# A change to a kernel

A Trainium2 kernel in Tile for eight cores. Each change is traced through the code before it is run; then its result is given, and at the end why.

## The inputs

From the reference program:

~~~python
kernel_name = 'mk_adaln_d1_jaxref_r4_c97d4c'
~~~

The reference program's inputs, by name, type and shape, before any split over the cores:

~~~text
L0_attn_x: bfloat16 [2, 2048, 256]
L0_attn_rms_mix_w: bfloat16 [256]
L0_attn_rms_ffn_w: bfloat16 [256]
L0_attn_Wg: bfloat16 [256, 256]
L0_attn_bg: bfloat16 [256]
L0_attn_Wv: bfloat16 [256, 256]
L0_attn_bv: bfloat16 [256]
L0_attn_Wd: bfloat16 [256, 256]
L0_attn_bd: bfloat16 [256]
L0_attn_W_gate: bfloat16 [768, 256]
L0_attn_W_up: bfloat16 [768, 256]
L0_attn_W_out: bfloat16 [256, 768]
L0_ffn_router_w: bfloat16 [256, 8]
L0_ffn_w1: bfloat16 [8, 256, 704]
L0_ffn_v1: bfloat16 [8, 256, 704]
L0_ffn_w2: bfloat16 [8, 704, 256]
L0_ffn_bias: bfloat16 [256]
L0_c: bfloat16 [2, 256]
L0_wmod: bfloat16 [256, 1536]
~~~

## The kernel

This version passes the check below.

~~~python
import numpy as np
from concourse import bass, mybir
from concourse.libnrt import ArmIdentity, get_dma_mask_from_physical
F32 = mybir.dt.float32
BF = mybir.dt.bfloat16
A = mybir.AluOpType
AF = mybir.ActivationFunctionType
ET = mybir.EngineType
X = mybir.AxisListType.X
G8 = [list(range(8))]
C = 160
R = C - 128
def input_shard_spec():
    return {"L0_attn_x": ("core_a", ("core_b", "hbm"), None), "L0_c": ("core_a", None)}
def kernel(tc, ins, outs):
    nc = tc.nc
    pid = nc.partition_id()
    onehot = np.zeros((8, 8), np.float32)
    for r in range(8):
        if r % 4:
            onehot[r, r - 1] = 1.0
    onehot_d = nc.inline_tensor(onehot, name="carry_onehot")
    with tc.sbuf_pool(name="sb", bufs=1) as sb, tc.psum_pool(name="ps", bufs=1) as ps, \
            tc.tile_pool(name="dram", bufs=1, space=bass.MemoryType.DRAM) as dram, \
            tc.manual_schedule(engines={ET.PE, ET.Activation, ET.DVE}):
        body(tc, nc, ins, outs, pid, onehot_d, sb, ps, dram)
def body(tc, nc, ins, outs, pid, onehot_d, sb, ps, dram):
    V, S, P, T, Y = nc.vector, nc.scalar, nc.gpsimd, nc.tensor, nc.sync
    x_d = ins["L0_attn_x"]
    LNEXP = "natural_log_exp_and_others"
    def bank(tag, bufs, dt):
        return ps.tile([128, 512 if dt == F32 else 1024], dt, name=tag, tag=tag, bufs=bufs)
    def pH(dt=F32):
        return bank("pH", 4, dt)
    def pA(dt=F32):
        return bank("pA", 2, dt)
    def pY(dt=F32):
        return bank("pY", 2, dt)
    def fl(ap):
        return ap.rearrange("p a b -> p (a b)")
    cols = sb.tile([128, 6, 2], BF, name="cols")
    S.dma_start(out=cols[:, 0, :], in_=ins["L0_c"][0].rearrange("(k p) -> p k", p=128), allow_slow_non_contiguous=True)
    S.preload_act_table_set(LNEXP)
    x = sb.tile([128, 4, 256], BF, name="x")
    Y.dma_start(out=x[:], in_=x_d[0].rearrange("(j p) d -> p j d", p=128))
    wmod = sb.tile([128, 2, 1536], BF, name="wmod", tag="wm")
    wmd = ins["L0_wmod"].rearrange("(k p) n -> p k n", p=128)
    Y.dma_start(out=wmod[:, :, 0:512], in_=wmd[:, :, 0:512])
    wnat = {}
    for n in ("Wd", "Wg", "Wv"):
        wnat[n] = sb.tile([128, 2, 256], BF, name="n_" + n)
        Y.dma_start(out=wnat[n][:], in_=ins["L0_attn_" + n].rearrange("(c p) d -> p c d", p=128))
    Y.dma_start(out=wmod[:, :, 512:1536], in_=wmd[:, :, 512:1536])
    names = [None, "L0_attn_rms_mix_w", "L0_attn_rms_ffn_w", "L0_attn_bg", "L0_attn_bv", "L0_attn_bd"]
    for i in range(1, 6):
        S.dma_start(out=cols[:, i, :], in_=ins[names[i]].rearrange("(k p) -> p k", p=128), allow_slow_non_contiguous=True)
    identb = sb.tile([128, 128], BF, name="identb")
    identf = sb.tile([128, 128], F32, name="identf")
    onesb = sb.tile([128, 128], BF, name="onesb")
    trib = sb.tile([128, 128], BF, name="trib")
    iotar = sb.tile([128, C], BF, name="iotar")
    slot = sb.tile([128, 2], F32, name="slot")
    zer = sb.tile([128, 512], F32, name="zer")
    eps5 = sb.tile([128, 1], F32, name="eps5")
    eps6 = sb.tile([128, 1], F32, name="eps6")
    V.memset(eps5[:], 1e-5)
    V.memset(eps6[:], 1e-6)
    V.memset(onesb[:], 1.0)
    V.memset(identb[:], 1.0)
    V.memset(identf[:], 1.0)
    V.memset(trib[:], 1.0)
    V.memset(zer[:], 0.0)
    P.affine_select(identf[:], identf[:], [[-1, 128]], A.is_equal, 0.0, base=0, channel_multiplier=1)
    P.affine_select(identb[:], identb[:], [[-1, 128]], A.is_equal, 0.0, base=0, channel_multiplier=1)
    ohm = sb.tile([128, 8], F32, name="ohm")
    P.dma_start(out=ohm[:], in_=onehot_d[bass.ds(pid, 1), :].to_broadcast([128, 8]))
    biasb = sb.tile([128, 256], BF, name="biasb")
    P.dma_start(out=biasb[:], in_=ins["L0_ffn_bias"][:].unsqueeze(0).to_broadcast([128, 256]))
    P.affine_select(trib[:], trib[:], [[1, 128]], A.is_gt, 0.0, base=0, channel_multiplier=-1)
    P.iota(iotar[:], [[1, C]], base=1, channel_multiplier=0, allow_small_or_imprecise_dtypes=True)
    P.iota(slot[:, 0:1], [[0, 1]], base=1, channel_multiplier=1, allow_small_or_imprecise_dtypes=True)
    for q in range(4):
        P.iota(slot[q * R:(q + 1) * R, 1:2], [[0, 1]], base=129, channel_multiplier=1, allow_small_or_imprecise_dtypes=True)
    for n in ("W_gate", "W_up"):
        wnat[n] = sb.tile([128, 6, 256], BF, name="n_" + n)
        Y.dma_start(out=wnat[n][:], in_=ins["L0_attn_" + n].rearrange("(c p) d -> p c d", p=128))
    wnat["W_out"] = sb.tile([128, 2, 768], BF, name="n_W_out")
    Y.dma_start(out=wnat["W_out"][:], in_=ins["L0_attn_W_out"].rearrange("(c p) d -> p c d", p=128))
    rwb = sb.tile([128, 2, 8], BF, name="rwb")
    Y.dma_start(out=rwb[:], in_=ins["L0_ffn_router_w"].rearrange("(k p) e -> p k e", p=128))
    w1 = sb.tile([128, 8, 2, 640], BF, name="w1")
    v1 = sb.tile([128, 8, 2, 640], BF, name="v1")
    wvt = sb.tile([128, 8, 2, 128], BF, name="wvt")
    w2 = sb.tile([128, 8, 5, 256], BF, name="w2")
    w2t = sb.tile([128, 8, 256], BF, name="w2t")
    for e in range(8):
        for wt, n in ((w1, "w1"), (v1, "v1")):
            Y.dma_start(out=wt[:, e], in_=ins["L0_ffn_" + n][e, :, 0:640].rearrange("(k p) f -> p k f", p=128))
        if e % 4 == 0:
            for k in range(2):
                for o, n in ((0, "w1"), (64, "v1")):
                    Y.dma_start(out=wvt[:, e:e + 4, k, o:o + 64], in_=ins["L0_ffn_" + n][e:e + 4, k * 128:(k + 1) * 128, 640:704].rearrange("e p f -> p e f"))
            Y.dma_start(out=w2t[64:128, e:e + 4], in_=ins["L0_ffn_w2"][e:e + 4, 640:704].rearrange("e p d -> p e d"))
        Y.dma_start(out=w2[:, e], in_=ins["L0_ffn_w2"][e, 0:640].rearrange("(k p) d -> p k d", p=128))
    sg0 = sb.tile([128, 2], F32, name="sg0")
    sc = sb.tile([128, 2], BF, name="sc")
    V.tensor_scalar(sg0[:], cols[:, 0, :], -1.0, 80.0, A.mult, A.min)
    S.activation(sg0[:], sg0[:], AF.Exp)
    st1 = sb.tile([128, 4, 6], F32, name="st1")
    mv1 = sb.tile([128, 4, 2], F32, name="mv1")
    rs1 = sb.tile([128, 4], F32, name="rs1")
    nm1 = sb.tile([128, 1], F32, name="nm1")
    z = sb.tile([128, 4, 256], F32, name="z", tag="s0")
    def stats(st, mv, j, src):
        V.bn_stats(st[:, j, :], src)
        V.bn_aggr(mv[:, j, :], st[:, j, :])
    def rstd(rs, mv, a, b):
        S.activation(rs[:, a:b], mv[:, a:b, 1], AF.Ln, bias=eps5[:])
        S.activation(rs[:, a:b], rs[:, a:b], AF.Exp, scale=-0.5)
    def zv(j):
        V.tensor_scalar(z[:, j, :], x[:, j, :], mv1[:, j, 0:1], rs1[:, j:j + 1], A.subtract, A.mult)
    stats(st1, mv1, 0, x[:, 0, :])
    stats(st1, mv1, 1, x[:, 1, :])
    V.tensor_scalar(sg0[:], sg0[:], 1.0, None, A.add)
    V.reciprocal(sg0[:], sg0[:])
    V.tensor_tensor(sc[:], sg0[:], cols[:, 0, :], A.mult)
    rstd(rs1, mv1, 0, 2)
    stats(st1, mv1, 2, x[:, 2, :])
    V.scalar_tensor_tensor(nm1[:], mv1[:, 0, 0:1], -1.0, rs1[:, 0:1], A.mult, A.mult)
    stats(st1, mv1, 3, x[:, 3, :])
    S.activation(z[:, 0, :], x[:, 0, :], AF.Identity, bias=nm1[:], scale=rs1[:, 0:1])
    rstd(rs1, mv1, 2, 4)
    zv(1)
    scb = sb.tile([128, 2, 128], BF, name="scb")
    P.tensor_copy(scb[:], sc[:].unsqueeze(2).to_broadcast([128, 2, 128]))
    pm = pY()
    def modcols(a, b):
        for j in range(a, b):
            for k in range(2):
                T.matmul(pm[:, j:j + 1], lhsT=wmod[:, k, j * 128:(j + 1) * 128], rhs=sc[:, k:k + 1], start=(k == 0), stop=(k == 1))
    modcols(0, 4)
    zv(2)
    zv(3)
    mod1 = sb.tile([128, 4], F32, name="mod1")
    ca1 = sb.tile([128, 2], F32, name="ca1")
    V.tensor_copy(mod1[:], pm[:, 0:4])
    V.tensor_scalar(ca1[:], mod1[:, 2:4], 1.0, None, A.add)
    sa = mod1[:, 0:2]
    h1T = sb.tile([128, 2, 512], F32, name="h1T", tag="s2")
    sq1 = sb.tile([128, 2, 512], BF, name="sq1", tag="sq")
    ptz = [pA(), pA()]
    for j in range(4):
        for k in range(2):
            T.transpose(ptz[k][:, j * 128:(j + 1) * 128], z[:, j, k * 128:(k + 1) * 128], identf[:])
    for k in range(2):
        S.activation(sq1[:, k, :], ptz[k][:], AF.Square, bias=sa[:, k:k + 1], scale=ca1[:, k:k + 1])
        V.tensor_scalar(h1T[:, k, :], ptz[k][:], ca1[:, k:k + 1], sa[:, k:k + 1], A.mult, A.add)
    wT, ptw = {}, {}
    for n in ("Wd", "Wg", "Wv"):
        wT[n] = sb.tile([128, 2, 256], BF, name="t_" + n)
        ptw[n] = pH(BF)
        for k in range(2):
            for c in range(2):
                T.transpose(ptw[n][:, k * 256 + c * 128:k * 256 + (c + 1) * 128], wnat[n][:, c, k * 128:(k + 1) * 128], identb[:])
    pr1 = pH()
    def ssq(pr, sq):
        for k in range(2):
            T.matmul(pr[:], lhsT=onesb[:], rhs=sq[:, k, :], start=(k == 0), stop=(k == 1))
    rr = sb.tile([128, 512], F32, name="rr")
    def rms(pr):
        S.activation(rr[:], pr[:], AF.Ln, bias=eps6[:], scale=1.0 / 256)
        S.activation(rr[:], rr[:], AF.Exp, scale=-0.5)
    ssq(pr1, sq1)
    rms(pr1)
    S.preload_act_table_set("sigmoid_and_others")
    colf = sb.tile([128, 6, 2], F32, name="colf")
    V.tensor_copy(colf[:, 1:6, :], cols[:, 1:6, :])
    for n in ("Wd", "Wg", "Wv"):
        V.tensor_copy(fl(wT[n][:]), ptw[n][:, 0:512])
    modcols(4, 12)
    pgb = pY()
    for o in (512, 1280):
        for k in range(2):
            T.matmul(pgb[:, (o > 512) * 256:(o > 512) * 256 + 256], lhsT=scb[:, k, :], rhs=wmod[:, k, o:o + 256], start=(k == 0), stop=(k == 1))
    xn = sb.tile([128, 2, 512], BF, name="xn")
    for k in range(2):
        V.scalar_tensor_tensor(xn[:, k, :], h1T[:, k, :], colf[:, 1, k:k + 1], rr[:], A.mult, A.mult)
    mod2 = sb.tile([128, 8], F32, name="mod2")
    gsrc = sb.tile([128, 514], F32, name="gsrc")
    gt1 = sb.tile([128, 514], F32, name="gt1")
    gab = sb.tile([128, 514], F32, name="gab")
    cb1 = sb.tile([128, 2], F32, name="cb1")
    V.tensor_copy(mod2[:], pm[:, 4:12])
    V.tensor_copy(gsrc[:, 0:512], pgb[:])
    sbm = mod2[:, 2:4]
    P.tensor_scalar(cb1[:], mod2[:, 4:6], 1.0, None, A.add)
    P.tensor_copy(gsrc[:, 512:514], mod2[:, 0:2])
    P.tensor_scalar(gt1[:], gsrc[:], 0.0, -0.5, A.is_ge, A.add)
    hloc = sb.tile([128, 2, 512], F32, name="hloc", tag="s0")
    Pc = sb.tile([128, 2, 512], F32, name="Pc", tag="s3")
    av = sb.tile([128, 2, 512], F32, name="av", tag="s1")
    xs = sb.tile([128, 2, 512], F32, name="xs", tag="selT")
    acts = {}
    send = sb.tile([128, 4], F32, name="send")
    for m in range(2):
        for n, f, bi in (("Wd", AF.Sigmoid, 5), ("Wg", AF.Sigmoid, 3), ("Wv", AF.Tanh, 4)):
            pg = pH()
            for k in range(2):
                T.matmul(pg[:], lhsT=wT[n][:, k, m * 128:(m + 1) * 128], rhs=xn[:, k, :], start=(k == 0), stop=(k == 1))
            t = sb.tile([128, 512], F32, name="act" + n, tag="act" + n, bufs=2)
            S.activation(t[:], pg[:], f, bias=colf[:, bi, m:m + 1])
            acts[n, m] = t
        P.tensor_tensor(xs[:, m, :], acts["Wg", m][:], acts["Wv", m][:], A.mult)
    S.preload_act_table_set(LNEXP)
    for m in range(2):
        V.tensor_scalar(av[:, m, :], acts["Wd", m][:], 0.998, 0.001, A.mult, A.add)
        V.tensor_tensor_scan(Pc[:, m, :], av[:, m, :], zer[:], 1.0, A.mult, A.add)
    V.tensor_copy(send[:, 0:2], Pc[:, :, 511])
    for m in range(2):
        V.tensor_tensor_scan(hloc[:, m, :], av[:, m, :], xs[:, m, :], 0.0, A.mult, A.add)
    V.tensor_copy(send[:, 2:4], hloc[:, :, 511])
    rec = sb.tile([128, 8, 4], F32, name="rec")
    with tc.collective(replica_groups=G8, shared_outs=[rec[:]], sems=1) as cc:
        inc = cc.remote_dma_broadcast_einops(rec[:], send[:], remote_sem=cc.sems[0], repeat="R p f -> S p R f")
        cc.wait_inc(cc.sems[0], inc, acquire=[rec[:]])
    P.tensor_tensor(gab[:], gsrc[:], gt1[:], A.mult)
    P.tensor_scalar(gab[:], gab[:], 0.125, 4.0, A.max, A.mult)
    P.tensor_tensor(gab[:], gab[:], gt1[:], A.mult)
    gaB, gbB, ga = gab[:, 0:256], gab[:, 256:512], gab[:, 512:514]
    diag = sb.tile([128, 2, 128], F32, name="diag")
    for k in range(2):
        P.tensor_scalar(diag[:, k, :], identf[:], ga[:, k:k + 1], None, A.mult)
    hh = sb.tile([128, 2, 512], F32, name="hh", tag="s1")
    V.tensor_tensor(hh[:], h1T[:], hloc[:], A.add)
    gbias = sb.tile([128, 256], F32, name="gbias")
    rw = sb.tile([128, 2, 8], F32, name="rw")
    P.tensor_tensor(gbias[:], gbB, biasb[:], A.mult)
    P.tensor_copy(rw[:], rwb[:])
    for n in ("W_gate", "W_up"):
        wT[n] = sb.tile([128, 2, 768], BF, name="t_" + n)
        for k in range(2):
            pt = pH(BF)
            for c in range(6):
                T.transpose(pt[:, c * 128:(c + 1) * 128], wnat[n][:, c, k * 128:(k + 1) * 128], identb[:])
            S.activation(wT[n][:, k, :], pt[:, 0:768], AF.Copy)
    woT = sb.tile([128, 6, 256], BF, name="woT")
    wo1 = sb.tile([128, 6, 256], BF, name="wo1", tag="yv")
    for h in range(2):
        pt = pH(BF)
        for f in range(3):
            for c in range(2):
                T.transpose(pt[:, f * 256 + c * 128:f * 256 + (c + 1) * 128], wnat["W_out"][:, c, (h * 3 + f) * 128:(h * 3 + f + 1) * 128], identb[:])
        S.activation(fl(wo1[:, h * 3:h * 3 + 3, :]), pt[:, 0:768], AF.Copy)
        P.tensor_tensor(woT[:, h * 3:h * 3 + 3, :], wo1[:, h * 3:h * 3 + 3, :], gaB.unsqueeze(1).to_broadcast([128, 3, 256]), A.mult)
    hin = sb.tile([128, 2], F32, name="hin")
    ss = sb.tile([128, 2, 8], F32, name="ss")
    sj = sb.tile([128, 2, 8], F32, name="sj")
    x1T = sb.tile([128, 2, 512], F32, name="x1T", tag="s2")
    sq2 = sb.tile([128, 2, 512], BF, name="sq2", tag="sq")
    V.memset(rec[:, 4, 0:2], 0.0)
    for m in range(2):
        V.tensor_tensor_scan(ss[:, m, :], rec[:, :, m], rec[:, :, 2 + m], 0.0, A.mult, A.add)
    V.tensor_tensor(sj[:], ss[:], ohm[:].unsqueeze(1).to_broadcast([128, 2, 8]), A.mult)
    V.reduce_sum(hin[:], sj[:], X)
    for m in range(2):
        V.scalar_tensor_tensor(x1T[:, m, :], Pc[:, m, :], hin[:, m:m + 1], hh[:, m, :], A.mult, A.add)
        S.activation(sq2[:, m, :], x1T[:, m, :], AF.Square)
    pr2 = pH()
    ssq(pr2, sq2)
    rms(pr2)
    S.preload_act_table_set("silu_and_others")
    xn2 = sb.tile([128, 2, 512], BF, name="xn2")
    for k in range(2):
        V.scalar_tensor_tensor(xn2[:, k, :], x1T[:, k, :], colf[:, 2, k:k + 1], rr[:], A.mult, A.mult)
    px = [(pA, pY)[j // 2]()[:, 0:256] for j in range(4)]
    def px_init(j):
        T.matmul(px[j], lhsT=identb[:], rhs=x[:, j, :], start=True, stop=False)
        for k in range(2):
            T.matmul(px[j][:, k * 128:(k + 1) * 128], lhsT=x1T[:, k, j * 128:(j + 1) * 128], rhs=diag[:, k, :], start=False, stop=False)
    px_init(0)
    px_init(1)
    hid = sb.tile([128, 6, 512], BF, name="hid")
    for f in range(6):
        pgt, pup = pH(), pH()
        for pt, n in ((pgt, "W_gate"), (pup, "W_up")):
            for k in range(2):
                T.matmul(pt[:], lhsT=wT[n][:, k, f * 128:(f + 1) * 128], rhs=xn2[:, k, :], start=(k == 0), stop=(k == 1))
        sg = sb.tile([128, 512], F32, name="sg", tag="actWd", bufs=2)
        S.activation(sg[:], pgt[:], AF.Silu)
        V.tensor_tensor(hid[:, f, :], sg[:], pup[:], A.mult)
    S.preload_act_table_set(LNEXP)
    px_init(2)
    px_init(3)
    for j in range(4):
        for f in range(6):
            T.matmul(px[j], lhsT=hid[:, f, j * 128:(j + 1) * 128], rhs=woT[:, f, :], start=False, stop=(f == 5))
    st2 = sb.tile([128, 4, 6], F32, name="st2")
    mv2 = sb.tile([128, 4, 2], F32, name="mv2")
    lnv = sb.tile([128, 4], F32, name="lnv")
    rs2 = sb.tile([128, 4], F32, name="rs2")
    sd2 = sb.tile([128, 4], F32, name="sd2")
    z2 = sb.tile([128, 4, 256], F32, name="z2", tag="s3")
    z2b = sb.tile([128, 4, 256], BF, name="z2b")
    h2T = sb.tile([128, 2, 512], F32, name="h2T", tag="s1")
    pl = pH()
    def r_stats(j):
        stats(st2, mv2, j, px[j])
        S.activation(lnv[:, j:j + 1], mv2[:, j, 1:2], AF.Ln, bias=eps5[:])
        S.activation(rs2[:, j:j + 1], lnv[:, j:j + 1], AF.Exp, scale=-0.5)
    def r_z(j):
        V.tensor_scalar(z2[:, j, :], px[j], mv2[:, j, 0:1], rs2[:, j:j + 1], A.subtract, A.mult)
        P.tensor_copy(z2b[:, j, :], z2[:, j, :])
    def r_tr(j):
        pt = pH()
        for k in range(2):
            T.transpose(pt[:, k * 128:(k + 1) * 128], z2[:, j, k * 128:(k + 1) * 128], identf[:])
        return pt
    def r_h(j, pt):
        tk = slice(j * 128, (j + 1) * 128)
        S.activation(h2T[:, 0, tk], pt[:, 0:128], AF.Identity, bias=sbm[:, 0:1], scale=cb1[:, 0:1])
        V.tensor_scalar(h2T[:, 1, tk], pt[:, 128:256], cb1[:, 1:2], sbm[:, 1:2], A.mult, A.add)
    def r_mm(j):
        tk = slice(j * 128, (j + 1) * 128)
        for k in range(2):
            T.matmul(pl[:, j * 8:(j + 1) * 8], lhsT=h2T[:, k, tk], rhs=rw[:, k, :], start=(k == 0), stop=(k == 1))
    r_stats(0)
    r_stats(1)
    r_z(0)
    p0 = r_tr(0)
    r_h(0, p0)
    r_stats(2)
    r_z(1)
    p1 = r_tr(1)
    r_mm(0)
    r_h(1, p1)
    r_stats(3)
    r_z(2)
    p2 = r_tr(2)
    r_mm(1)
    r_z(3)
    r_h(2, p2)
    p3 = r_tr(3)
    r_mm(2)
    r_h(3, p3)
    r_mm(3)
    m8 = sb.tile([128, 4, 8], F32, name="m8")
    Mb = sb.tile([128, 4, 8], BF, name="Mb")
    pg_ = sb.tile([128, 2, 8, 4], F32, name="pg_")
    ex = sb.tile([128, 4, 8], F32, name="ex")
    Z = sb.tile([128, 4], F32, name="Z")
    plv = pl[:, 0:32].rearrange("p (j e) -> p j e", j=4)
    for j in range(4):
        V.max(m8[:, j, :], pl[:, j * 8:(j + 1) * 8])
    V.tensor_tensor(Mb[:], plv, m8[:, :, 1:2].to_broadcast([128, 4, 8]), A.is_ge)
    pp = pH()
    T.matmul(pp[:, 0:32], lhsT=trib[:], rhs=fl(Mb[:]), start=True, stop=False)
    for i in range(3):
        for j in range(i + 1, 4):
            T.matmul(pp[:, j * 8:(j + 1) * 8], lhsT=onesb[:], rhs=Mb[:, i, :], start=False, stop=(i == 2))
    V.tensor_tensor(ex[:], plv, m8[:, :, 0:1].to_broadcast([128, 4, 8]), A.subtract)
    S.activation(ex[:], ex[:], AF.Exp)
    S.activation(sd2[:], lnv[:], AF.Exp, scale=0.5)
    S.preload_act_table_set("gelu_and_others")
    posv = pg_[:, 0].rearrange("p e j -> p j e")
    gatev = pg_[:, 1].rearrange("p e j -> p j e")
    V.scalar_tensor_tensor(posv, pp[:, 0:32].rearrange("p (j e) -> p j e", j=4), 1.0, Mb[:], A.add, A.mult)
    sel = sb.tile([128, 8, 4, C], BF, name="sel", tag="wm")
    def mksel(e):
        for j in range(4):
            V.tensor_scalar(sel[:, e, j, :], iotar[:], pg_[:, 0, e, j:j + 1], None, A.is_equal)
    def gather(e):
        pg = pA()
        for k in range(2):
            for j in range(4):
                T.matmul(pg[:, k * C:(k + 1) * C], lhsT=z2b[:, j, k * 128:(k + 1) * 128], rhs=sel[:, e, j, :], start=(j == 0), stop=(j == 3))
        hs = sb.tile([128, 2, C], BF, name="hs", tag="hs", bufs=2)
        for k in range(2):
            S.activation(hs[:, k, :], pg[:, k * C:(k + 1) * C], AF.Identity, bias=sbm[:, k:k + 1], scale=cb1[:, k:k + 1])
        return hs
    mksel(0)
    hs = gather(0)
    V.reduce_sum(Z[:], ex[:], X)
    V.reciprocal(Z[:], Z[:])
    V.tensor_tensor(ex[:], ex[:], Mb[:], A.mult)
    V.tensor_tensor(gatev, ex[:], Z[:].unsqueeze(2).to_broadcast([128, 4, 8]), A.mult)
    mksel(1)
    ptp = pH()
    T.transpose(ptp[0:64, 0:128], pg_[:].rearrange("p t e j -> p (t e j)"), identf[:])
    pgT = sb.tile([64, 128], BF, name="pgT")
    V.tensor_copy(pgT[:], ptp[0:64, 0:128])
    scr = dram.tile([2, 8, 512], BF, name="scr")
    Y.dma_start(out=scr[:].rearrange("t e (j p) -> (t e j) p", j=4), in_=pgT[:])
    def bcast(s):
        t = sb.tile([128, 2, 512], BF, name="pgB", tag="pgB", bufs=3)
        if s < 8:
            Y.dma_start(out=t[:], in_=scr[:, s, :].unsqueeze(0).to_broadcast([128, 2, 512]))
        else:
            for q in range(4):
                Y.dma_start(out=t[q * R:(q + 1) * R], in_=scr[:, (s - 8) * 4 + q, :].unsqueeze(0).to_broadcast([R, 2, 512]))
        return t
    order = [0, 1, 2, 3, 8, 4, 5, 6, 7, 9]
    pgB = {s: bcast(s) for s in order}
    x2b = sb.tile([128, 4, 256], F32, name="x2b", tag="s0")
    for j in range(4):
        P.tensor_scalar(x2b[:, j, :], z2[:, j, :], sd2[:, j:j + 1], mv2[:, j, 0:1], A.mult, A.add)
        P.tensor_tensor(x2b[:, j, :], x2b[:, j, :], gbias[:], A.add)
    selT = sb.tile([128, 10, 512], BF, name="selT", tag="selT")
    yv = sb.tile([128, 10, 256], BF, name="yv", tag="yv")
    acc = [pA(), pY()]
    accj = [acc[j // 2][:, (j % 2) * 256:(j % 2) * 256 + 256] for j in range(4)]
    he = {}
    def up(e, half):
        pw, pv = pH(), pH()
        for i in range(3):
            f = half * 3 + i
            for pt, wt in ((pw, w1), (pv, v1)) if f < 5 else ((pw, wvt),):
                for k in range(2):
                    lhsT = wt[:, e, k, f * 128:f * 128 + 128] if f < 5 else wvt[:, e, k, :]
                    T.matmul(pt[:, i * C:(i + 1) * C], lhsT=lhsT, rhs=hs[:, k, :], start=(k == 0), stop=(k == 1))
        gl = sb.tile([128, 3 * C], BF, name="gl", tag="gl", bufs=3)
        n = (3 - half) * C
        S.activation(gl[:, 0:n], pw[:, 0:n], AF.Gelu)
        if half:
            S.activation(gl[64:128, n:n + C], pw[0:64, n:n + C], AF.Gelu)
        return pw, pv, gl
    def mul(e, half, pw, pv, gl):
        n = (3 - half) * C
        V.tensor_tensor(fl(he[e][:, half * 3:half * 3 + 3 - half, :]), gl[:, 0:n], pv[:, 0:n], A.mult)
        if half:
            V.tensor_tensor(he[e][64:128, 5, :], gl[64:128, n:n + C], pw[64:128, n:n + C], A.mult)
    def down(e):
        pt = pY()
        for f in range(6):
            if f < 5:
                T.matmul(pt[:, 0:256], lhsT=he[e][:, f, 0:128], rhs=w2[:, e, f, :], start=(f == 0), stop=False)
            else:
                T.matmul(pt[:, 0:256], lhsT=he[e][64:128, 5, 0:128], rhs=w2t[64:128, e, :], start=False, stop=True)
        return pt
    def downr(g):
        pt = pY()
        for f in range(6):
            for q in range(4):
                e = g * 4 + q
                o = pt[q * R:(q + 1) * R, 0:256]
                if f < 5:
                    T.matmul(o, lhsT=he[e][:, f, 128:C], rhs=w2[:, e, f, :], start=(f == 0), stop=False, tile_position=(0, q * 32))
                else:
                    T.matmul(o, lhsT=he[e][64:128, 5, 128:C], rhs=w2t[64:128, e, :], start=False, stop=True, tile_position=(64, q * 32))
        return pt
    def ev(s, pt):
        V.tensor_tensor(yv[:, s, :], pt[:, 0:256], gbB, A.mult)
    def mkT(s):
        V.scalar_tensor_tensor(selT[:, s, :], pgB[s][:, 0, :], slot[:, s // 8:s // 8 + 1], pgB[s][:, 1, :], A.is_equal, A.mult)
    def comb(s, j):
        T.matmul(accj[j], lhsT=selT[:, s, j * 128:(j + 1) * 128], rhs=yv[:, s, :], start=(s == 0 and j % 2 == 0), stop=(s == 9 and j % 2 == 1))
    for e in range(8):
        he[e] = sb.tile([128, 6, C], BF, name="he", tag="he", bufs=6)
        u0 = up(e, 0)
        hs_n = gather(e + 1) if e < 7 else None
        mul(e, 0, *u0)
        if e:
            pd = down(e - 1)
        if e < 6:
            mksel(e + 2)
        if e:
            ev(e - 1, pd)
        if e == 5:
            pd8 = downr(0)
        if e > 1:
            for j in range(4):
                comb(e - 2, j)
        u1 = up(e, 1)
        mul(e, 1, *u1)
        if e == 5:
            ev(8, pd8)
            mkT(8)
        if e:
            mkT(e - 1)
        hs = hs_n
    mkT(7)
    mkT(9)
    for j in range(4):
        comb(6, j)
        comb(8, j)
    pd = down(7)
    ev(7, pd)
    pd = downr(1)
    ev(9, pd)
    for j in range(4):
        comb(7, j)
    dst = sb.tile([128, 8, 4, 256], BF, name="dst", tag="w1")
    mine = sb.tile([128, 4, 256], BF, name="mine")
    o = outs[0].rearrange("b (q j p) d -> p (b q) j d", j=4, p=128)
    for j in range(4):
        comb(9, j)
    for j in range(4):
        V.tensor_tensor(mine[:, j, :], accj[j], x2b[:, j, :], A.add)
    with tc.collective(replica_groups=G8, shared_outs=[dst[:]], sems=4) as cc:
        for arm in tc.SwitchCoreId([ET.Pool], n=256):
            base = int(arm) - int(arm) % 8
            chip = [ArmIdentity(base + i, n=256) for i in range(8)]
            peers = {a.logical % 8: a.pa for a in chip}
            r, t = arm.logical % 8, peers[0]
            if r:
                for j in range(4):
                    cc.remote_dma(dst[:, r, j], mine[:, j], remote_sem=cc.sems[j], pid=t.pnc, routing_id=t.rid,
                                  dma_engine_mask=get_dma_mask_from_physical(arm.pa.phys, t.phys))
            else:
                cc.wait_entry_barrier(synchronizes=[dst[:]])
                tot = sum(bin(get_dma_mask_from_physical(peers[q].phys, t.phys)).count("1") for q in range(1, 8))
                for j in range(4):
                    cc.wait_inc(cc.sems[j], tot, acquire=[dst[:, 1:8, j]])
    Y.dma_start(out=o[:, 0], in_=mine[:], cond=(pid == 0))
    for j in range(4):
        Y.dma_start(out=o[:, 1:8, j], in_=dst[:, 1:8, j], cond=(pid == 0))
~~~

## The check

Each version is built for the chip and then run in the instruction-level simulator with its race detector on. The run must end, and the outputs must be finite and agree with the reference within bounds. A version can fail by a data race, a semaphore race, a deadlock, NaN or inf, wrong values, a read of memory that it has not written, or a refusal by the build. The simulator fills memory that was never written with NaN and refuses most reads of bytes that still belong to an earlier tile. Tile gives a tile its slot at its first write; tiles of one tag take their slots in the order in which the code first writes them, while other ready work may be reordered; a deadlock over slots is found when the kernel is built.

## Change 1, to the kernel above

~~~diff
--- before.py
+++ after.py
@@ -22,7 +22,7 @@
     onehot_d = nc.inline_tensor(onehot, name="carry_onehot")
     with tc.sbuf_pool(name="sb", bufs=1) as sb, tc.psum_pool(name="ps", bufs=1) as ps, \
             tc.tile_pool(name="dram", bufs=1, space=bass.MemoryType.DRAM) as dram, \
-            tc.manual_schedule(engines={ET.PE, ET.Activation, ET.DVE}):
+            tc.manual_schedule(engines={ET.PE, ET.Activation, ET.DVE, ET.Pool}):
         body(tc, nc, ins, outs, pid, onehot_d, sb, ps, dram)
 def body(tc, nc, ins, outs, pid, onehot_d, sb, ps, dram):
     V, S, P, T, Y = nc.vector, nc.scalar, nc.gpsimd, nc.tensor, nc.sync
@@ -38,7 +38,7 @@
         return bank("pY", 2, dt)
     def fl(ap):
         return ap.rearrange("p a b -> p (a b)")
-    cols = sb.tile([128, 6, 2], BF, name="cols")
+    cols = sb.tile([128, 1, 2], BF, name="cols")
     S.dma_start(out=cols[:, 0, :], in_=ins["L0_c"][0].rearrange("(k p) -> p k", p=128), allow_slow_non_contiguous=True)
     S.preload_act_table_set(LNEXP)
     x = sb.tile([128, 4, 256], BF, name="x")
@@ -52,8 +52,9 @@
         Y.dma_start(out=wnat[n][:], in_=ins["L0_attn_" + n].rearrange("(c p) d -> p c d", p=128))
     Y.dma_start(out=wmod[:, :, 512:1536], in_=wmd[:, :, 512:1536])
     names = [None, "L0_attn_rms_mix_w", "L0_attn_rms_ffn_w", "L0_attn_bg", "L0_attn_bv", "L0_attn_bd"]
+    prow = sb.tile([10, 128], BF, name="prow")
     for i in range(1, 6):
-        S.dma_start(out=cols[:, i, :], in_=ins[names[i]].rearrange("(k p) -> p k", p=128), allow_slow_non_contiguous=True)
+        Y.dma_start(out=prow[i * 2 - 2:i * 2], in_=ins[names[i]].rearrange("(k p) -> k p", p=128))
     identb = sb.tile([128, 128], BF, name="identb")
     identf = sb.tile([128, 128], F32, name="identf")
     onesb = sb.tile([128, 128], BF, name="onesb")
@@ -70,6 +71,8 @@
     V.memset(identf[:], 1.0)
     V.memset(trib[:], 1.0)
     V.memset(zer[:], 0.0)
+    junk = sb.tile([128, 512], BF, name="junk")
+    V.memset(junk[:], 0.0)
     P.affine_select(identf[:], identf[:], [[-1, 128]], A.is_equal, 0.0, base=0, channel_multiplier=1)
     P.affine_select(identb[:], identb[:], [[-1, 128]], A.is_equal, 0.0, base=0, channel_multiplier=1)
     ohm = sb.tile([128, 8], F32, name="ohm")
@@ -102,6 +105,10 @@
                     Y.dma_start(out=wvt[:, e:e + 4, k, o:o + 64], in_=ins["L0_ffn_" + n][e:e + 4, k * 128:(k + 1) * 128, 640:704].rearrange("e p f -> p e f"))
             Y.dma_start(out=w2t[64:128, e:e + 4], in_=ins["L0_ffn_w2"][e:e + 4, 640:704].rearrange("e p d -> p e d"))
         Y.dma_start(out=w2[:, e], in_=ins["L0_ffn_w2"][e, 0:640].rearrange("(k p) d -> p k d", p=128))
+    def warm(n):
+        pj = pH()
+        for _ in range(n):
+            T.matmul(pj[:], lhsT=onesb[:], rhs=junk[:], start=True, stop=True)
     sg0 = sb.tile([128, 2], F32, name="sg0")
     sc = sb.tile([128, 2], BF, name="sc")
     V.tensor_scalar(sg0[:], cols[:, 0, :], -1.0, 80.0, A.mult, A.min)
@@ -138,7 +145,9 @@
         for j in range(a, b):
             for k in range(2):
                 T.matmul(pm[:, j:j + 1], lhsT=wmod[:, k, j * 128:(j + 1) * 128], rhs=sc[:, k:k + 1], start=(k == 0), stop=(k == 1))
+    warm(9)
     modcols(0, 4)
+    warm(4)
     zv(2)
     zv(3)
     mod1 = sb.tile([128, 4], F32, name="mod1")
@@ -154,7 +163,8 @@
             T.transpose(ptz[k][:, j * 128:(j + 1) * 128], z[:, j, k * 128:(k + 1) * 128], identf[:])
     for k in range(2):
         S.activation(sq1[:, k, :], ptz[k][:], AF.Square, bias=sa[:, k:k + 1], scale=ca1[:, k:k + 1])
-        V.tensor_scalar(h1T[:, k, :], ptz[k][:], ca1[:, k:k + 1], sa[:, k:k + 1], A.mult, A.add)
+        q = 1 - k
+        V.tensor_scalar(h1T[:, q, :], ptz[q][:], ca1[:, q:q + 1], sa[:, q:q + 1], A.mult, A.add)
     wT, ptw = {}, {}
     for n in ("Wd", "Wg", "Wv"):
         wT[n] = sb.tile([128, 2, 256], BF, name="t_" + n)
@@ -174,7 +184,9 @@
     rms(pr1)
     S.preload_act_table_set("sigmoid_and_others")
     colf = sb.tile([128, 6, 2], F32, name="colf")
-    V.tensor_copy(colf[:, 1:6, :], cols[:, 1:6, :])
+    ptc = pH(BF)
+    T.transpose(ptc[:, 0:10], prow[:], identb[0:10, 0:10])
+    V.tensor_copy(fl(colf[:, 1:6, :]), ptc[:, 0:10])
     for n in ("Wd", "Wg", "Wv"):
         V.tensor_copy(fl(wT[n][:]), ptw[n][:, 0:512])
     modcols(4, 12)
@@ -193,9 +205,9 @@
     V.tensor_copy(mod2[:], pm[:, 4:12])
     V.tensor_copy(gsrc[:, 0:512], pgb[:])
     sbm = mod2[:, 2:4]
-    P.tensor_scalar(cb1[:], mod2[:, 4:6], 1.0, None, A.add)
-    P.tensor_copy(gsrc[:, 512:514], mod2[:, 0:2])
-    P.tensor_scalar(gt1[:], gsrc[:], 0.0, -0.5, A.is_ge, A.add)
+    V.tensor_scalar(cb1[:], mod2[:, 4:6], 1.0, None, A.add)
+    V.tensor_copy(gsrc[:, 512:514], mod2[:, 0:2])
+    warm(3)
     hloc = sb.tile([128, 2, 512], F32, name="hloc", tag="s0")
     Pc = sb.tile([128, 2, 512], F32, name="Pc", tag="s3")
     av = sb.tile([128, 2, 512], F32, name="av", tag="s1")
@@ -223,19 +235,18 @@
     with tc.collective(replica_groups=G8, shared_outs=[rec[:]], sems=1) as cc:
         inc = cc.remote_dma_broadcast_einops(rec[:], send[:], remote_sem=cc.sems[0], repeat="R p f -> S p R f")
         cc.wait_inc(cc.sems[0], inc, acquire=[rec[:]])
-    P.tensor_tensor(gab[:], gsrc[:], gt1[:], A.mult)
-    P.tensor_scalar(gab[:], gab[:], 0.125, 4.0, A.max, A.mult)
-    P.tensor_tensor(gab[:], gab[:], gt1[:], A.mult)
+    hh = sb.tile([128, 2, 512], F32, name="hh", tag="s1")
+    V.tensor_tensor(hh[:], h1T[:], hloc[:], A.add)
+    V.tensor_scalar(gt1[:], gsrc[:], 0.0, -0.5, A.is_ge, A.add)
+    V.tensor_tensor(gab[:], gsrc[:], gt1[:], A.mult)
+    V.tensor_scalar(gab[:], gab[:], 0.125, 4.0, A.max, A.mult)
+    V.tensor_tensor(gab[:], gab[:], gt1[:], A.mult)
     gaB, gbB, ga = gab[:, 0:256], gab[:, 256:512], gab[:, 512:514]
     diag = sb.tile([128, 2, 128], F32, name="diag")
     for k in range(2):
         P.tensor_scalar(diag[:, k, :], identf[:], ga[:, k:k + 1], None, A.mult)
-    hh = sb.tile([128, 2, 512], F32, name="hh", tag="s1")
-    V.tensor_tensor(hh[:], h1T[:], hloc[:], A.add)
     gbias = sb.tile([128, 256], F32, name="gbias")
     rw = sb.tile([128, 2, 8], F32, name="rw")
-    P.tensor_tensor(gbias[:], gbB, biasb[:], A.mult)
-    P.tensor_copy(rw[:], rwb[:])
     for n in ("W_gate", "W_up"):
         wT[n] = sb.tile([128, 2, 768], BF, name="t_" + n)
         for k in range(2):
@@ -252,6 +263,8 @@
                 T.transpose(pt[:, f * 256 + c * 128:f * 256 + (c + 1) * 128], wnat["W_out"][:, c, (h * 3 + f) * 128:(h * 3 + f + 1) * 128], identb[:])
         S.activation(fl(wo1[:, h * 3:h * 3 + 3, :]), pt[:, 0:768], AF.Copy)
         P.tensor_tensor(woT[:, h * 3:h * 3 + 3, :], wo1[:, h * 3:h * 3 + 3, :], gaB.unsqueeze(1).to_broadcast([128, 3, 256]), A.mult)
+    P.tensor_tensor(gbias[:], gbB, biasb[:], A.mult)
+    P.tensor_copy(rw[:], rwb[:])
     hin = sb.tile([128, 2], F32, name="hin")
     ss = sb.tile([128, 2, 8], F32, name="ss")
     sj = sb.tile([128, 2, 8], F32, name="sj")
@@ -310,15 +323,16 @@
     def r_z(j):
         V.tensor_scalar(z2[:, j, :], px[j], mv2[:, j, 0:1], rs2[:, j:j + 1], A.subtract, A.mult)
         P.tensor_copy(z2b[:, j, :], z2[:, j, :])
+    pt2 = [pH(), pH()]
     def r_tr(j):
-        pt = pH()
-        for k in range(2):
-            T.transpose(pt[:, k * 128:(k + 1) * 128], z2[:, j, k * 128:(k + 1) * 128], identf[:])
-        return pt
-    def r_h(j, pt):
-        tk = slice(j * 128, (j + 1) * 128)
-        S.activation(h2T[:, 0, tk], pt[:, 0:128], AF.Identity, bias=sbm[:, 0:1], scale=cb1[:, 0:1])
-        V.tensor_scalar(h2T[:, 1, tk], pt[:, 128:256], cb1[:, 1:2], sbm[:, 1:2], A.mult, A.add)
+        for k in range(2):
+            T.transpose(pt2[k][:, j * 128:(j + 1) * 128], z2[:, j, k * 128:(k + 1) * 128], identf[:])
+    def r_h(k, a, eng):
+        tk = slice(a * 128, (a + 2) * 128)
+        if eng is S:
+            S.activation(h2T[:, k, tk], pt2[k][:, tk], AF.Identity, bias=sbm[:, k:k + 1], scale=cb1[:, k:k + 1])
+        else:
+            V.tensor_scalar(h2T[:, k, tk], pt2[k][:, tk], cb1[:, k:k + 1], sbm[:, k:k + 1], A.mult, A.add)
     def r_mm(j):
         tk = slice(j * 128, (j + 1) * 128)
         for k in range(2):
@@ -326,28 +340,29 @@
     r_stats(0)
     r_stats(1)
     r_z(0)
-    p0 = r_tr(0)
-    r_h(0, p0)
+    r_tr(0)
     r_stats(2)
     r_z(1)
-    p1 = r_tr(1)
+    r_tr(1)
+    r_stats(3)
+    r_h(0, 0, S)
+    r_h(1, 0, S)
+    r_z(2)
+    r_tr(2)
     r_mm(0)
-    r_h(1, p1)
-    r_stats(3)
-    r_z(2)
-    p2 = r_tr(2)
+    r_z(3)
+    r_tr(3)
     r_mm(1)
-    r_z(3)
-    r_h(2, p2)
-    p3 = r_tr(3)
+    r_h(0, 2, S)
+    r_h(1, 2, V)
     r_mm(2)
-    r_h(3, p3)
     r_mm(3)
     m8 = sb.tile([128, 4, 8], F32, name="m8")
     Mb = sb.tile([128, 4, 8], BF, name="Mb")
     pg_ = sb.tile([128, 2, 8, 4], F32, name="pg_")
     ex = sb.tile([128, 4, 8], F32, name="ex")
     Z = sb.tile([128, 4], F32, name="Z")
+    warm(1)
     plv = pl[:, 0:32].rearrange("p (j e) -> p j e", j=4)
     for j in range(4):
         V.max(m8[:, j, :], pl[:, j * 8:(j + 1) * 8])
@@ -357,6 +372,7 @@
     for i in range(3):
         for j in range(i + 1, 4):
             T.matmul(pp[:, j * 8:(j + 1) * 8], lhsT=onesb[:], rhs=Mb[:, i, :], start=False, stop=(i == 2))
+    warm(2)
     V.tensor_tensor(ex[:], plv, m8[:, :, 0:1].to_broadcast([128, 4, 8]), A.subtract)
     S.activation(ex[:], ex[:], AF.Exp)
     S.activation(sd2[:], lnv[:], AF.Exp, scale=0.5)
@@ -436,8 +452,7 @@
             else:
                 T.matmul(pt[:, 0:256], lhsT=he[e][64:128, 5, 0:128], rhs=w2t[64:128, e, :], start=False, stop=True)
         return pt
-    def downr(g):
-        pt = pY()
+    def downr(g, pt):
         for f in range(6):
             for q in range(4):
                 e = g * 4 + q
@@ -450,9 +465,11 @@
     def ev(s, pt):
         V.tensor_tensor(yv[:, s, :], pt[:, 0:256], gbB, A.mult)
     def mkT(s):
-        V.scalar_tensor_tensor(selT[:, s, :], pgB[s][:, 0, :], slot[:, s // 8:s // 8 + 1], pgB[s][:, 1, :], A.is_equal, A.mult)
+        P.scalar_tensor_tensor(selT[:, s, :], pgB[s][:, 0, :], slot[:, s // 8:s // 8 + 1], pgB[s][:, 1, :], A.is_equal, A.mult)
     def comb(s, j):
         T.matmul(accj[j], lhsT=selT[:, s, j * 128:(j + 1) * 128], rhs=yv[:, s, :], start=(s == 0 and j % 2 == 0), stop=(s == 9 and j % 2 == 1))
+    for s in order:
+        mkT(s)
     for e in range(8):
         he[e] = sb.tile([128, 6, C], BF, name="he", tag="he", bufs=6)
         u0 = up(e, 0)
@@ -465,7 +482,7 @@
         if e:
             ev(e - 1, pd)
         if e == 5:
-            pd8 = downr(0)
+            pd8 = downr(0, pY())
         if e > 1:
             for j in range(4):
                 comb(e - 2, j)
@@ -473,18 +490,13 @@
         mul(e, 1, *u1)
         if e == 5:
             ev(8, pd8)
-            mkT(8)
-        if e:
-            mkT(e - 1)
         hs = hs_n
-    mkT(7)
-    mkT(9)
     for j in range(4):
         comb(6, j)
         comb(8, j)
     pd = down(7)
     ev(7, pd)
-    pd = downr(1)
+    pd = downr(1, pA())
     ev(9, pd)
     for j in range(4):
         comb(7, j)
~~~

### Trace

1. The hunks in order, without judgement.
 - `ET.Pool` joins the manual engines.
 - `cols` shrinks to [128,1,2]. Five SP DMAs fill a new `prow` [10,128] BF.
 - `junk` [128,512] BF is added with a memset, and `warm(n)` writes a fresh `pH` bank.
 - `warm(9)` and `warm(4)` go around `modcols(0, 4)`.
 - The `h1T` halves are written in the opposite order.
 - `colf` now comes from a PE transpose into `ptc` (`pH`).
 - `cb1`, the `gsrc` tail, `gt1` and `gab` move to VectorE. `hh` moves up, `gbias` and `rw` move down, and `warm(3)` is added.
 - The router uses two `pt2` banks with half-width `r_h`. `warm(1)` and `warm(2)` are added.
 - `downr` takes its bank, and the last call takes a `pA`.
 - `mkT` moves to Pool, before the expert loop.

2. Does `prow` give the old `colf`? For i=1 the destination is rows 0:2; for i=3, rows 4:6; for i=5, rows 8:10. Ten rows are all written. Row (i-1)*2+k holds `[k*128+p]`. The transpose places it in column (i-1)*2+k of `ptc`, and `fl(colf[:, 1:6, :])` has the same flat index. The operands are [10,128] and identity [10,10], so the output is [128,10]. The Trainium skill's PSUM page says a 2-byte transpose writes slots in pairs; ten unit-step elements from an even start are five aligned words. VectorE may read bf16 there. No remaining line reads `cols[:, 1:]`; the two readers in the `sg0`/`sc` chain use index 0.

3. Can `ptc` get a bank? Tiles of `pH` are first written in the order pj, pj, Wd, Wg, Wv, pr1, ptc. Strict rotation over four slots would give Wd=2, Wg=3, Wv=0, pr1=1, ptc=2. The Wd bank is freed by `V.tensor_copy(fl(wT[n][:]), ...)`, which follows `V.tensor_copy(fl(colf...), ptc...)` on VectorE: a cycle, if slots rotate.

4. Do they rotate? In the passing kernel `acc[1]` holds one of two `pY` slots from e=2 to the end, while `down(2)`, `down(3)` and the rest each take a `pY`. Rotation would hand `down(3)` the slot of `acc[1]`, whose release needs later combs, so that kernel could not run. Slots therefore come from whichever is free. For `ptc` that is the bank of `pr1`, freed by the Ln in `rms(pr1)`. That Ln needs only `ssq` (earlier on PE) and the `Square` work before it on ScalarE. The cycle of step 3 does not arise.

5. Other warm banks. `junk` and `onesb` are both memset, so the products are 0. Each pj is released by its own matmuls. `warm(3)` waits at most for the `ptw` copies, which precede it on VectorE and need nothing later on PE. At `warm(1)` the live banks are at most `pl`, `pt2[0]`, `pt2[1]`; a fourth is available. `pp` may need a released bank, and that of pj or `pt2` serves.

6. Does `modcols(4, 12)` damage `pm[:, 0:4]`? `start` clears bits, not data, and `mod1` was already copied. The warm banks are separate banks, so no open group loses its bits.

7. The `h1T` swap: q=1 then q=0, so both halves are written, and each uses its own `ca1` and `sa` column. ScalarE starts on `ptz[0]` while VectorE starts on `ptz[1]`.

8. The gate move. On VectorE: `mod2`, `gsrc[:, 0:512]`, `cb1`, the `gsrc` tail, then the scans, `hh`, `gt1`, `gab`. Every byte of `gsrc` 0:514 is written before `gt1` reads it. `hh` takes tag `s1` after the last reader of `av`, the `hloc` scan, which precedes it on the same queue. All Pool operands that remain here are in SBUF.

9. Does fixed Pool order lock? Pool runs setup, `scb`, `xs`, broadcast and wait, `diag`, `woT`, `gbias`, `rw`, `z2b`, `x2b`, `mkT`, final exchange. The broadcast needs `send`, which needs `xs`, earlier on Pool. After the wait, `diag` needs `gab`; VectorE reaches `gab` before `V.memset(rec[:, 4, 0:2], 0.0)`, the first VectorE access that needs the acquire. Each core sends ahead of its own wait. `woT` needs ScalarE copies that do not depend on a later Pool instruction. `x2b` needs `sd2`, `mv2`, `z2`, `gbias`, all produced without a later Pool instruction.

10. The router. `r_h(0, 0, S)` reads columns 0:256 after `r_tr(0)` and `r_tr(1)`. `r_tr(2)` writes the same banks at 256:384; Tile orders same-bank pairs across engines, so PE waits for ScalarE, whose work precedes `r_tr(2)`'s result. The second halves cover 256:512 after `r_tr(3)`. `r_mm(0)` and `r_mm(1)` read only 0:256 of `h2T`; `r_mm(2)` and `r_mm(3)` follow both later `r_h`. Each `pl` group closes before the next opens. `rw` is written on Pool well before.

11. Pool `mkT`: for s=0,1,2 the three `pgB` slots fill; the fourth, s=3, waits for mkT(0), and s=8 for mkT(1). The loop uses the same `order` through s=9, so reads match DMA order with no inversion. `selT` reuses the slot of `xs`, last read by the `hloc` scan. Scalar `slot` is [128,1] fp32; positions up to 160 are exact in bf16. Operands are SBUF only. Whether the build takes `scalar_tensor_tensor` on GpSimd is not stated by the Trainium skill; pointer-scalar `tensor_scalar` and `tensor_tensor` already run there.

12. Banks at the tail: `gather(7)` runs at e=6 and its `pA` is freed by the `hs` activations, so `downr(1, pA())` takes that slot while `acc[0]` keeps the other. At e=5 `downr(0, pY())` waits for `ev(4)`, which precedes `ev(8)`. `he` with 6 slots: he[6] waits for he[0], released by `downr(0)`.

13. Space: the large tiles come to about 203,900 bytes per partition, small ones about 1,950, and the additions (`junk` 1,024, `prow` 256) bring about 207,100 against about 212,800. The kernel grows by about 1.3 KiB and fits.

14. No fault is found. The riskiest new access is `ptc`'s bank ahead of the `ptw` copies, closed by the Ln inside `rms(pr1)`. What remains open is the builder's acceptance of the Pool `scalar_tensor_tensor` and Pool under manual order. The forecast is that the version passes.

Verdict before the run: it passes the check (chance of passing: 83 in 100).

### Result

The version was refused by the build.

~~~text
ValueError: I-744: Engine Pool is invalid for TensorScalarPtr instruction. Must be DVE. A scalar_tensor_tensor runs only on the Vector engine (DVE), and the compiler refuses the program. Use nc.vector.scalar_tensor_tensor
~~~

## Trying a fix

The message refuses a Pool instruction: a scalar_tensor_tensor, built as TensorScalarPtr, runs only on DVE. The change turned `V.scalar_tensor_tensor` in `mkT` into `P.scalar_tensor_tensor`, and the new loop `for s in order:` issues it ten times. Steps 11 and 14 left its acceptance open. Every other printed scalar_tensor_tensor (`nm1`, `xn`, `x1T`, `xn2`, `posv`) is on `V`, so `mkT` is the only such slip. The repair has to form (position is_equal slot) times gate from instructions that Pool takes. The passing kernel ran a pointer-scalar `tensor_scalar` for `diag`, an is_ge `tensor_scalar` for `gt1`, and `tensor_tensor` multiplies, all on Pool. Two such instructions replace the fused one. Going back to `V`, as the message suggests, would also build, but it would undo the move of `mkT` to Pool.

~~~diff
--- before.py
+++ after.py
@@ -466,5 +466,6 @@
         V.tensor_tensor(yv[:, s, :], pt[:, 0:256], gbB, A.mult)
     def mkT(s):
-        P.scalar_tensor_tensor(selT[:, s, :], pgB[s][:, 0, :], slot[:, s // 8:s // 8 + 1], pgB[s][:, 1, :], A.is_equal, A.mult)
+        P.tensor_scalar(selT[:, s, :], pgB[s][:, 0, :], slot[:, s // 8:s // 8 + 1], None, A.is_equal)
+        P.tensor_tensor(selT[:, s, :], selT[:, s, :], pgB[s][:, 1, :], A.mult)
     def comb(s, j):
         T.matmul(accj[j], lhsT=selT[:, s, j * 128:(j + 1) * 128], rhs=yv[:, s, :], start=(s == 0 and j % 2 == 0), stop=(s == 9 and j % 2 == 1))
~~~

Both instructions are kinds that Pool already runs. The intermediate is 0 or 1, exact in bf16, so the product equals the fused result. The in-place multiply keeps every element on its own partition, and Tile orders the pair. No tile is added, so the space total stays at about 207,100 bytes, and each `pgB` slot is still released in `order`. The remaining risk is a second fault that the refusal hid, such as Pool under manual order around the exchanges, or the new PSUM banks. Chance of passing: 84 in 100.

The patched version passed the check.

The run confirms that the build accepts both Pool instructions in `mkT` and that the outputs agree; the version was not run on a chip. It cures the fault for the check and adds no order beyond the dependence of the multiply on the compare. `mkT` stays on Pool before the expert loop. Given up is the fused form: twenty Pool instructions instead of ten. The code shows no other place to mend.

## Why change 1 failed

The rule is one of engine and instruction: a `scalar_tensor_tensor` is legal on VectorE only. It comes from the build's message. Shapes, dtypes, slots and order play no part, since the engine alone decides.

Before the change the same call in `mkT` was issued as `V.scalar_tensor_tensor`, on the engine that the rule demands, and that protected it.

On a chip. The build refuses this version, so no program exists and nothing reaches a chip.

The trace in hindsight. Step 11 went wrong. It checked operands and memory, then left the builder's acceptance of `scalar_tensor_tensor` on GpSimd open, with the remark that "pointer-scalar `tensor_scalar` and `tensor_tensor` already run there". That took the legality of the two parts as support for the fused instruction. Step 14 left the point open and still named the bank of `ptc` as the riskiest new access.

The printed code gave a hint, not a proof: before the change every `scalar_tensor_tensor` is issued on `V`, while Pool's compute instructions are `tensor_scalar`, `tensor_tensor`, `tensor_copy`, `iota` and `affine_select`. A first use of an instruction on an engine deserved the top rank.

Step 9 is wrong to place a wait in Pool's order ("broadcast and wait", "After the wait, `diag` needs `gab`"). By default `cc.wait_inc` only declares the count; it executes nothing and holds no engine. Later accesses of `rec` on this core wait, the first being `V.memset(rec[:, 4, 0:2], 0.0)`. The conclusion that nothing locks there stands.

The patched version passed, so the slot, space and Pool-order conclusions of the other steps are not contradicted by that run.

To carry over. When a change moves a fused instruction such as `scalar_tensor_tensor` to Pool, check that exact instruction for that engine; that `tensor_scalar` and `tensor_tensor` run there does not make the fused form legal.
